# A change to a kernel

A Trainium2 kernel in Tile for eight cores. Each change is traced through the code before it is run; then its result is given, and at the end why.

## The inputs

From the reference program:

~~~python
kernel_name = 'mk_seq_postln_d1_jaxref_r8_7fd003'
~~~

The reference program's inputs, by name, type and shape, before any split over the cores:

~~~text
L0_attn_x: bfloat16 [8, 256, 128]
L0_ffn_wqkv: bfloat16 [2, 128, 1536]
L0_ffn_q_scale: bfloat16 [2, 64]
L0_ffn_k_scale: bfloat16 [2, 64]
L0_ffn_wo: bfloat16 [2, 512, 128]
L0_ffn_ln_g: bfloat16 [2, 128]
L0_ffn_ln_b: bfloat16 [2, 128]
L0_ffn_w1: bfloat16 [2, 128, 682]
L0_ffn_b1: bfloat16 [2, 682]
L0_ffn_w2: bfloat16 [2, 341, 128]
L0_ffn_b2: bfloat16 [2, 128]
~~~

## The kernel

This version passes the check below.

~~~python
import math
from contextlib import ExitStack
import ml_dtypes
import numpy as np
import concourse.bass as bass
from concourse import mybir
F32 = mybir.dt.float32
BF = mybir.dt.bfloat16
ALU = mybir.AluOpType
ACT = mybir.ActivationFunctionType
AX = mybir.AxisListType
NEG = -1.0e30
LN_EPS = 1e-5
SS_SCALE = float(2.0**20)
R_BACK = float(2.0**10)
R_CLIP = 1e12 / R_BACK
LN_EXP_SET = "natural_log_exp_and_others"
GELU_SET = "gelu_and_others"
CT1 = 136
def input_shard_spec():
    return {"L0_attn_x": (("core_a", "core_b", "hbm"), None, None)}
def _consts():
    p = np.arange(128)
    ident = np.eye(128, dtype=np.float32)
    m0 = np.where((p[None, :] <= p[:, None]) & (p[:, None] - p[None, :] <= 64), 0.0, NEG)
    m1 = np.full((128, 128), NEG)
    for q in range(64):
        for c in range(64):
            if c <= q:
                m1[q, c] = 0.0
                m1[64 + q, 64 + c] = 0.0
            if c >= q:
                m1[q, 64 + c] = 0.0
                m1[64 + q, c] = 0.0
    cen = ident - 1.0 / 128.0
    ones_mean = np.full((128, 128), 1.0 / 128.0)
    mask4 = np.zeros((128, 4))
    mask4[p, (p // 8) % 4] = 1.0
    ind = np.zeros((128, 2))
    ind[:64, 0] = 1.0
    ind[64:, 1] = 1.0
    one = np.ones((128, 2))
    pack = [ident, mask4, ind, one, m0, m0.T, m1, m1.T, cen, ones_mean, 2 * ident]
    names = ["ident", "mask4", "ind", "one", "m0", "mt0", "m1", "mt1", "cen", "mean", "two"]
    offs, o = {}, 0
    for n, a in zip(names, pack):
        offs[n] = (o, a.shape[1])
        o += a.shape[1]
    arr = np.concatenate(pack, axis=1).astype(ml_dtypes.bfloat16)
    n = 256
    dh = 64
    half = np.arange(0, dh, 2, dtype=np.float64)
    inv = 1.0 / 10000.0 ** (half / dh)
    t = np.arange(n, dtype=np.float64)
    fr = t[:, None] * inv[None, :]
    base = (half + 0.4 * dh) / (1.4 * dh)
    sc = base[None, :] ** ((t - n // 2) / 32.0)[:, None]
    cos, sin = np.cos(fr), np.sin(fr)
    tab = np.zeros((2, 128, 2, 2, 64))
    for s, f in ((0, sc * 8.0), (1, 1.0 / sc)):
        f = f * R_BACK
        c2 = np.concatenate([cos * f, cos * f], axis=1)
        s2 = np.concatenate([sin * f, -sin * f], axis=1)
        tab[:, :, 0, s, :] = c2.reshape(2, 128, 64)
        tab[:, :, 1, s, :] = s2.reshape(2, 128, 64)
    tab = tab.transpose(1, 0, 2, 3, 4).reshape(128, 512).astype(np.float32)
    return arr, offs, tab
def kernel(tc, ins, outs):
    nc = tc.nc
    E = mybir.EngineType
    with ExitStack() as st:
        sb = st.enter_context(tc.tile_pool(name="sb", bufs=1))
        wk = st.enter_context(tc.tile_pool(name="wk", bufs=2))
        ps = st.enter_context(tc.tile_pool(name="ps", bufs=8, space=bass.MemoryType.PSUM))
        st.enter_context(tc.manual_schedule(engines={E.PE, E.Activation, E.DVE, E.Pool, E.SP}))
        _body(tc, nc, sb, wk, ps, ins, outs)
def _body(tc, nc, sb, wk, ps, ins, outs):
    x_in = ins["L0_attn_x"]
    wqkv_in, wo_in = ins["L0_ffn_wqkv"], ins["L0_ffn_wo"]
    w1_in, w2_in = ins["L0_ffn_w1"], ins["L0_ffn_w2"]
    carr, offs, tabarr = _consts()
    cdram = nc.inline_tensor(carr, name="consts_bf")
    tdram = nc.inline_tensor(tabarr, name="rope_tab")
    def bank(shape, dt=F32):
        return ps.tile(shape, dt, name="bank")
    V, S, G, T = nc.vector, nc.scalar, nc.gpsimd, nc.tensor
    mm = T.matmul
    acc = dict(start=False, stop=True, skip_group_check=True)
    ct1 = sb.tile([128, CT1], BF, name="ct1")
    ct2 = sb.tile([128, carr.shape[1] - CT1], BF, name="ct2")
    xt = sb.tile([128, 2, 128], BF, name="xt")
    nc.scalar.dma_start(out=ct1[:], in_=cdram[:, 0:CT1])
    nc.sync.dma_start(out=xt[:], in_=x_in[0].rearrange("(p two) d -> p two d", two=2))
    S.preload_act_table_set(LN_EXP_SET)
    def C(n):
        o, w = offs[n]
        return ct1[:, o : o + w] if o < CT1 else ct2[:, o - CT1 : o - CT1 + w]
    ident = C("ident")
    W, WO, W1, W2 = [], [], [], []
    for l in range(2):
        W.append(sb.tile([128, 3, 8, 64], BF, name=f"wqkv{l}"))
        WO.append(sb.tile([128, 4, 128], BF, name=f"wo{l}"))
        W1.append(sb.tile([128, 2, 384], BF, name=f"w1_{l}"))
        W2.append(sb.tile([128, 3, 128], BF, name=f"w2_{l}"))
    tabf = sb.tile([128, 512], F32, name="tabf")
    qsk = sb.tile([128, 2, 2, 64], BF, name="qsk")
    lnr = sb.tile([4, 128], BF, name="lnr")
    b1r = sb.tile([1, 2, 2, 384], BF, name="b1r")
    b2r = sb.tile([1, 2, 128], BF, name="b2r")
    onesz = sb.tile([1, 257], BF, name="onesz")
    xv = sb.tile([128, 16, 9], BF, name="xv")
    H = [sb.tile([128, 257], BF, name=f"h{l}") for l in range(2)]
    OT = [sb.tile([128, 4, 257], BF, name=f"ot{l}") for l in range(2)]
    U = [sb.tile([128, 3, 257], BF, name=f"u{l}") for l in range(2)]
    epst = sb.tile([128, 1], F32, name="epst")
    V.memset(epst[:], LN_EPS)
    mhalf = sb.tile([128, 1], F32, name="mhalf")
    V.memset(mhalf[:], -0.5)
    G.memset(xv[:], 1.0)
    G.memset(onesz[:], 1.0)
    G.memset(onesz[:, 0:1], 0.0)
    G.memset(H[0][:, 0:1], 0.0)
    G.memset(b1r[:, :, :, 341:384], 0.0)
    for l in range(2):
        G.memset(W1[l][:, :, 341:384], 0.0)
        G.memset(W2[l][:, 2, :], 0.0)
        G.memset(OT[l][:, :, 0:1], 0.0)
        G.memset(U[l][:, :, 0:1], 0.0)
    nc.sync.dma_start(out=tabf[:], in_=tdram[:, :])
    for s, nm in ((0, "L0_ffn_q_scale"), (1, "L0_ffn_k_scale")):
        nc.sync.dma_start(out=qsk[:, :, s, :], in_=ins[nm][:, :].unsqueeze(0).to_broadcast([128, 2, 64]))
    nc.sync.dma_start(out=W[0][:].rearrange("p s h d -> p (s h d)"), in_=wqkv_in[0])
    nc.sync.dma_start(out=ct2[:], in_=cdram[:, CT1:])
    for l in range(2):
        if l:
            nc.sync.dma_start(out=W[l][:].rearrange("p s h d -> p (s h d)"), in_=wqkv_in[l])
        for g in range(2):
            nc.sync.dma_start(
                out=WO[l][64 * g : 64 * g + 64, :, :],
                in_=wo_in[l, 256 * g : 256 * g + 256, :].rearrange("(i d) m -> d i m", d=64),
            )
        nc.sync.dma_start(out=W1[l][:, :, 0:341], in_=w1_in[l].rearrange("p (s c) -> p s c", s=2))
        if not l:
            nc.sync.dma_start(out=lnr[0:2, :], in_=ins["L0_ffn_ln_g"][:, :])
            nc.sync.dma_start(out=lnr[2:4, :], in_=ins["L0_ffn_ln_b"][:, :])
            nc.sync.dma_start(
                out=b1r[:, :, :, 0:341], in_=ins["L0_ffn_b1"][:, :].rearrange("l (s c) -> l s c", s=2).unsqueeze(0)
            )
            nc.sync.dma_start(out=b2r[:], in_=ins["L0_ffn_b2"][:, :].unsqueeze(0))
        nc.sync.dma_start(out=W2[l][:, 0:2, :], in_=w2_in[l, 0:256, :].rearrange("(c p) m -> p c m", p=128))
        nc.sync.dma_start(out=W2[l][0:85, 2, :], in_=w2_in[l, 256:341, :])
    def ln_tok(src_ap, out_ap, tag):
        stt = wk.tile([128, 6], F32, name="bst_" + tag)
        V.bn_stats(stt[:], src_ap)
        mv = wk.tile([128, 2], F32, name="bmv_" + tag)
        V.bn_aggr(mv[:], stt[:])
        r = wk.tile([128, 1], F32, name="rs_" + tag)
        if tag == "z":
            ve = wk.tile([128, 1], F32, name="ve_" + tag)
            G.tensor_tensor(ve[:], mv[:, 1:2], epst[:], op=ALU.add)
            G.tensor_tensor(r[:], ve[:], mhalf[:], op=ALU.pow)
        else:
            lv = wk.tile([128, 1], F32, name="lv_" + tag)
            S.activation(lv[:], mv[:, 1:2], ACT.Ln, bias=epst[:])
            S.activation(r[:], lv[:], ACT.Exp, scale=-0.5)
        V.tensor_scalar(out_ap, src_ap, mv[:, 0:1], r[:], op0=ALU.subtract, op1=ALU.mult)
    x0 = sb.tile([128, 2, 128], BF, name="x0")
    xTs = sb.tile([128, 128], BF, name="xTs")
    xm4 = sb.tile([128, 4, 128], BF, name="xm4")
    pxT = [bank([128, 128]), bank([128, 128])]
    for b in pxT:
        mm(b[:], xt[:, 0, :], ident, start=True, stop=True)
    S.activation(xTs[:], pxT[0][:], ACT.Copy)
    V.tensor_tensor(
        xm4[:],
        pxT[1][:].unsqueeze(1).to_broadcast([128, 4, 128]),
        C("mask4").unsqueeze(2).to_broadcast([128, 4, 128]),
        op=ALU.mult,
    )
    S.activation(xv[:, :, 0:8], xt[:, 0, :].rearrange("p (h e) -> p h e", h=16), ACT.Copy)
    sc0 = 1.0 / math.sqrt(8.0)
    negm0 = sb.tile([128, 16], BF, name="negm0")
    P0 = sb.tile([128, 16, 64], BF, name="P0")
    sbk = []
    for rg in range(4):
        b = bank([128, 4, 64])
        sbk.append(b)
        r = slice(32 * rg, 32 * rg + 32)
        for sg in range(2):
            c = slice(64 * sg, 64 * sg + 64)
            mm(b[c, :, :], xTs[r, c], xm4[r, :, c], start=True, stop=True, tile_position=(32 * rg, 64 * sg))
    po = bank([128, 16, 9])
    for rg in range(4):
        V.tensor_reduce(negm0[:, 4 * rg : 4 * rg + 4], sbk[rg][:], axis=AX.X, op=ALU.max, negate=True)
    ln_tok(xt[:, 1, :], x0[:, 1, :], "a")
    def s0_max(rg):
        for sg in range(2):
            c = slice(64 * sg, 64 * sg + 64)
            for j in range(4):
                k = 4 * rg + j
                mm(sbk[rg][c, j, :], negm0[c, k : k + 1].to_broadcast([64, 64]), ident[c, c], **acc)
        S.activation(P0[:, 4 * rg : 4 * rg + 4, :], sbk[rg][:], ACT.Exp, scale=sc0)
    def s0_pv(rg):
        for h in range(4 * rg, 4 * rg + 4):
            for sg in range(2):
                c = slice(64 * sg, 64 * sg + 64)
                mm(po[c, h, :], P0[c, h, :], xv[c, h, :], start=True, stop=True)
    s0_max(0)
    s0_max(1)
    for rg in range(4):
        if rg + 2 < 4:
            s0_max(rg + 2)
        s0_pv(rg)
    rd0 = sb.tile([128, 16], F32, name="rd0")
    V.reciprocal(rd0[:], po[:, :, 8])
    a0 = sb.tile([128, 16, 8], F32, name="a0")
    V.tensor_tensor(a0[:], po[:, :, 0:8], rd0[:].unsqueeze(2).to_broadcast([128, 16, 8]), op=ALU.mult)
    r0 = sb.tile([128, 128], F32, name="r0")
    V.tensor_tensor(r0[:], a0[:].rearrange("p h e -> p (h e)"), xt[:, 0, :], op=ALU.add)
    ln_tok(r0[:], x0[:, 0, :], "b")
    X0T = sb.tile([128, 256], BF, name="X0T")
    pT0 = [bank([128, 2, 128]), bank([128, 2, 128])]
    for b in pT0:
        for par in (1, 0):
            mm(b[:, par, :], x0[:, par, :], ident, start=True, stop=True)
    pv = [b[:].rearrange("p r i -> p i r") for b in pT0]
    S.activation(H[0][0:64, 0:256].rearrange("p (i r) -> p i r", r=2), pv[0][0:64], ACT.Copy)
    V.tensor_copy(H[0][64:128, 1:257].rearrange("p (i r) -> p i r", r=2), pv[1][64:128])
    S.activation(X0T[:].rearrange("p (i r) -> p i r", r=2), pv[0], ACT.Copy)
    lnc = sb.tile([128, 4], F32, name="lnc")
    lbc = sb.tile([128, 2], BF, name="lbc")
    tab, WOC = [None] * 2, [None] * 2
    def prep_tab(l):
        tb = sb.tile([128, 2, 2, 8, 64], BF, name=f"tab{l}")
        tab[l] = tb
        for t in range(2):
            for ab in range(2):
                o = 128 * (2 * t + ab)
                G.tensor_tensor(
                    tb[:, t, ab].rearrange("p (i s) d -> p i (s d)", s=2),
                    tabf[:, o : o + 128].unsqueeze(1).to_broadcast([128, 4, 128]),
                    qsk[:, l, :, :].rearrange("p s d -> p (s d)").unsqueeze(1).to_broadcast([128, 4, 128]),
                    op=ALU.mult,
                )
    def prep_ln():
        plc = bank([128, 4])
        mm(plc[:], lnr[:], ident[0:4, 0:4], start=True, stop=True)
        V.tensor_copy(lnc[:], plc[:])
        V.tensor_copy(lbc[:], plc[:, 2:4])
    def prep_wo(l):
        rs = sb.tile([128, 8], F32, name=f"wors{l}")
        V.tensor_reduce(rs[:], WO[l][:].rearrange("p i (f m) -> p (i f) m", f=2), axis=AX.X, op=ALU.add)
        V.tensor_scalar(rs[:], rs[:], -1.0 / 128.0, None, op0=ALU.mult)
        woc = sb.tile([128, 4, 2, 128], BF, name=f"woc{l}")
        rsv = rs[:].rearrange("p (i f) -> p i f", f=2)
        for f in range(2):
            same = slice(64 * f, 64 * f + 64)
            other = slice(64 - 64 * f, 128 - 64 * f)
            sbc = rsv[:, :, f : f + 1].to_broadcast([128, 4, 64])
            G.tensor_tensor(woc[:, :, f, same], WO[l][:, :, same], sbc, op=ALU.add)
            G.tensor_copy(woc[:, :, f, other], sbc)
        WOC[l] = woc
    QK, VT = {}, {}
    def attention(l, t):
        Hl, Wl, tb = H[l], W[l], tab[l]
        c0 = 128 * t
        hT = Hl[:, c0 : c0 + 128]
        AB = wk.tile([128, 2, 4, 2, 2, 64], BF, name="AB")
        sqs, pqks = [], []
        for g in range(2):
            pqT = bank([128, 4, 128])
            for c in range(4):
                s, h = c % 2, 4 * g + 2 * (c // 2)
                mm(pqT[:, c, :], Wl[:, s, h : h + 2, :].rearrange("p h d -> p (h d)"), hT, start=True, stop=True)
            sq = wk.tile([128, 4, 128], BF, name=f"sq{g}")
            S.activation(sq[:], pqT[:], ACT.Square)
            sqs.append(sq)
        yield
        pss = bank([128, 16])
        for g in range(2):
            pqk = bank([128, 8, 64])
            mm(
                pqk[:].rearrange("p (h s) d -> p h s d", s=2),
                hT,
                Wl[:, 0:2, 4 * g : 4 * g + 4, :].rearrange("p s h d -> p h s d"),
                start=True,
                stop=True,
            )
            for c in range(4):
                k = 8 * g + 4 * (c // 2) + c % 2
                mm(pss[:, k : k + 3 : 2], sqs[g][:, c, :], C("ind"), start=True, stop=True)
            lns = wk.tile([128, 8], F32, name="lns")
            S.activation(lns[:], pss[:, 8 * g : 8 * g + 8], ACT.Ln, scale=SS_SCALE)
            rr = wk.tile([128, 8], F32, name="rr")
            S.activation(rr[:], lns[:], ACT.Exp, scale=-0.5)
            qn = wk.tile([128, 8, 64], BF, name="qn")
            V.scalar_tensor_tensor(
                qn[:], rr[:].unsqueeze(2).to_broadcast([128, 8, 64]), R_CLIP, pqk[:], op0=ALU.min, op1=ALU.mult
            )
            A = AB[:, 0, :, :, g, :].rearrange("p i s d -> p (i s) d")
            B = AB[:, 1, :, :, g, :].rearrange("p i s (f e) -> p (i s) f e", f=2)
            V.tensor_tensor(A, qn[:], tb[:, t, 0], op=ALU.mult)
            for f in range(2):
                es, eo = slice(32 * f, 32 * f + 32), 1 - f
                V.tensor_tensor(B[:, :, eo, :], qn[:, :, es], tb[:, t, 1, :, es], op=ALU.mult)
            yield
        pvv = bank([128, 512])
        mm(pvv[:], hT, Wl[:, 2, :, :], start=True, stop=True)
        v = wk.tile([128, 8, 64], BF, name=f"v{t}")
        S.activation(v[:].rearrange("p h d -> p (h d)"), pvv[:], ACT.Copy)
        VT[t] = v
        if t == 1:
            pvm = bank([128, 512])
            mm(pvm[0:64, :], Hl[:, 128:192], Wl[:, 2, :, :], start=True, stop=True)
            mm(pvm[64:128, :], Hl[:, 64:128], Wl[:, 2, :, :], start=True, stop=True)
            vm = wk.tile([128, 8, 64], BF, name="vmix")
            S.activation(vm[:].rearrange("p h d -> p (h d)"), pvm[:], ACT.Copy)
        yield
        qk = wk.tile([128, 4, 2, 128], BF, name=f"qk{t}")
        QK[t] = qk
        for hf in range(2):
            pr = bank([128, 2, 2, 128])
            for ii in range(2):
                i = 2 * hf + ii
                for s in range(2):
                    mm(pr[:, ii, s, :], AB[:, 0, i, s].rearrange("p g d -> p (g d)"), ident, start=True, stop=False)
                    mm(pr[:, ii, s, :], AB[:, 1, i, s].rearrange("p g d -> p (g d)"), ident, start=False, stop=True)
            S.activation(qk[:, 2 * hf : 2 * hf + 2, :, :], pr[:], ACT.Copy)
        yield
        k0 = QK[0]
        mS, mT = (C("m0"), C("mt0")) if t == 0 else (C("m1"), C("mt1"))
        negm = wk.tile([128, 8], BF, name="negm")
        pSs = []
        for g in range(2):
            pS = bank([128, 4, 128])
            mm(pS[:], ident, mS.unsqueeze(1).to_broadcast([128, 4, 128]), start=True, stop=True)
            pSs.append(pS)
        for g in range(2):
            gr = slice(64 * g, 64 * g + 64)
            pS = pSs[g]
            for i in range(4):
                if t == 0:
                    mm(pS[:, i, :], qk[gr, i, 0, :], qk[gr, i, 1, :], **acc)
                else:
                    mm(pS[:, i, 0:64], qk[gr, i, 0, :], qk[gr, i, 1, 0:64], **acc)
                    mm(pS[0:64, i, 64:128], qk[gr, i, 0, 0:64], k0[gr, i, 1, 64:128], **acc)
                    mm(pS[64:128, i, 64:128], qk[gr, i, 0, 64:128], qk[gr, i, 1, 64:128], **acc)
            V.tensor_reduce(negm[:, 4 * g : 4 * g + 4], pS[:], axis=AX.X, op=ALU.max, negate=True)
        pSTs = []
        for g in range(2):
            pST = bank([128, 4, 128])
            mm(pST[:], ident, mT.unsqueeze(1).to_broadcast([128, 4, 128]), start=True, stop=True)
            pSTs.append(pST)
        for g in range(2):
            gr = slice(64 * g, 64 * g + 64)
            pST = pSTs[g]
            for i in range(4):
                if t == 0:
                    mm(pST[:, i, :], qk[gr, i, 1, :], qk[gr, i, 0, :], **acc)
                else:
                    mm(pST[0:64, i, :], qk[gr, i, 1, 0:64], qk[gr, i, 0, :], **acc)
                    mm(pST[64:128, i, 0:64], k0[gr, i, 1, 64:128], qk[gr, i, 0, 0:64], **acc)
                    mm(pST[64:128, i, 64:128], qk[gr, i, 1, 64:128], qk[gr, i, 0, 64:128], **acc)
        yield
        PT = []
        for g in range(2):
            for i in range(4):
                k = 4 * g + i
                mm(pSTs[g][:, i, :], negm[:, k : k + 1].to_broadcast([128, 128]), ident, **acc)
            pt = wk.tile([128, 4, 128], BF, name=f"pt{g}")
            S.activation(pt[:], pSTs[g][:], ACT.Exp)
            PT.append(pt)
        yield
        pd = bank([128, 8])
        pn = bank([128, 4, 128])
        for g in range(2):
            gr = slice(64 * g, 64 * g + 64)
            for i in range(4):
                mm(pd[:, 4 * g + i : 4 * g + i + 1], PT[g][:, i, :], C("one")[:, 0:1], start=True, stop=True)
            for i in range(4):
                h = 4 * g + i
                if t == 0:
                    mm(pn[gr, i, :], v[:, h, :], PT[g][:, i, :], start=True, stop=True)
                else:
                    mm(pn[gr, i, 0:64], vm[:, h, :], PT[g][:, i, 0:64], start=True, stop=True)
                    mm(pn[gr, i, 64:128], v[:, h, :], PT[g][:, i, 64:128], start=True, stop=True)
        rd = wk.tile([128, 8], BF, name="rd")
        with nc.allow_low_precision(reason="softmax denominators multiply bf16 values"):
            V.reciprocal(rd[:], pd[:])
        nsb = wk.tile([128, 4, 128], BF, name="nsb")
        S.activation(nsb[:], pn[:], ACT.Copy)
        pR = bank([128, 4, 128])
        for g in range(2):
            for i in range(4):
                k = 4 * g + i
                mm(pR[64 * g : 64 * g + 64, i, :], rd[:, k : k + 1].to_broadcast([128, 64]), ident, start=True, stop=True)
        V.tensor_tensor(OT[l][:, :, 1 + c0 : 129 + c0], nsb[:], pR[:], op=ALU.mult)
        yield
    PGA = {}
    def ffn_bias(l, t):
        pg = bank([128, 3, 128])
        pa = bank([128, 3, 128])
        for pp, s in ((pg, 1), (pa, 0)):
            for c in range(3):
                cs = slice(128 * c, 128 * c + 128)
                mm(pp[:, c, :], b1r[0:1, l, s, cs], onesz[0:1, 1:129], start=(c == 0), stop=True, skip_group_check=True)
                mm(pp[:, c, :], W1[l][:, s, cs], lbc[:, l : l + 1].to_broadcast([128, 128]), **acc)
        PGA[t] = pg, pa
    def ffn_a(l, t):
        c0 = 128 * t
        ph = bank([128, 128])
        mm(ph[:], C("cen"), H[l][:, c0 : c0 + 128], start=True, stop=False)
        for f in range(2):
            o = c0 + 1 - f
            for i in range(4):
                mm(ph[:], WOC[l][:, i, f, :], OT[l][:, i, o : o + 128], start=False, stop=(f == 1 and i == 3))
        sq = wk.tile([128, 128], BF, name="hsq")
        S.activation(sq[:], ph[:], ACT.Square)
        pvr = bank([128, 128])
        mm(pvr[:], C("mean"), sq[:], start=True, stop=True)
        lv = wk.tile([128, 128], F32, name="hlv")
        S.activation(lv[:], pvr[:], ACT.Ln, bias=epst[:])
        r = wk.tile([128, 128], F32, name="hrs")
        S.activation(r[:], lv[:], ACT.Exp, scale=-0.5)
        hn = wk.tile([128, 128], BF, name="hn")
        V.scalar_tensor_tensor(hn[:], ph[:], lnc[:, l : l + 1], r[:], op0=ALU.mult, op1=ALU.mult)
        yield
        pg, pa = PGA[t]
        for pp, s in ((pg, 1), (pa, 0)):
            for c in range(3):
                mm(pp[:, c, :], W1[l][:, s, 128 * c : 128 * c + 128], hn[:], **acc)
    def ffn_b(l, t):
        pg, pa = PGA[t]
        c0 = 128 * t
        gl = wk.tile([128, 3, 128], BF, name="gl")
        S.activation(gl[:], pg[:], ACT.Gelu)
        V.tensor_tensor(U[l][:, :, 1 + c0 : 129 + c0], pa[:], gl[:], op=ALU.mult)
    def next_h(l, t):
        c0 = 128 * t
        ph = bank([128, 128])
        mm(ph[:], ident, H[l][:, c0 : c0 + 128], start=True, stop=True)
        for f in range(2):
            rows = slice(64 * f, 64 * f + 64)
            o = c0 + 1 - f
            mm(ph[rows, :], b2r[0:1, l, rows], onesz[0:1, o : o + 128], **acc)
            for i in range(4):
                mm(ph[rows, :], WO[l][:, i, rows], OT[l][:, i, o : o + 128], **acc)
            for c in range(3):
                mm(ph[rows, :], W2[l][:, c, rows], U[l][:, c, o : o + 128], **acc)
        V.tensor_copy(H[l + 1][:, c0 : c0 + 128], ph[:])
    mine = sb.tile([128, 2, 128], BF, name="mine")
    def final_a(t):
        c = slice(1 + 128 * t, 129 + 128 * t)
        pz = bank([128, 128])
        mm(pz[:], X0T[:, 128 * t : 128 * t + 128], C("two"), start=True, stop=False)
        for l in range(2):
            mm(pz[:], onesz[0:1, 1:129], b2r[0:1, l, :], start=False, stop=False)
            for i in range(4):
                mm(pz[:], OT[l][:, i, c], WO[l][:, i, :], start=False, stop=False)
        for k in range(3):
            mm(pz[:], U[0][:, k, c], W2[0][:, k, :], start=False, stop=False)
        return pz
    def final_b(t, pz):
        c = slice(1 + 128 * t, 129 + 128 * t)
        for k in range(3):
            mm(pz[:], U[1][:, k, c], W2[1][:, k, :], start=False, stop=(k == 2))
        ln_tok(pz[:], mine[:, t, :], "z")
    def interleave(a, b, skew):
        ga, gb = [a, b]
        n = 0
        da = db = False
        while not (da and db):
            if not da:
                da = next(ga, "end") == "end"
            if n >= skew and not db:
                db = next(gb, "end") == "end"
            n += 1
    prep_tab(0)
    prep_wo(0)
    prep_tab(1)
    prep_wo(1)
    prep_ln()
    for l in range(2):
        interleave(attention(l, 0), attention(l, 1), 2)
        fa = [ffn_a(l, t) for t in range(2)]
        for t in range(2):
            ffn_bias(l, t)
            next(fa[t])
        S.preload_act_table_set(GELU_SET)
        for t in range(2):
            next(fa[t], None)
            ffn_b(l, t)
        if l == 0:
            S.preload_act_table_set(LN_EXP_SET)
            for t in range(2):
                next_h(l, t)
        else:
            pz = [final_a(t) for t in range(2)]
            for t in range(2):
                final_b(t, pz[t])
    every = sb.tile([128, 8, 2, 128], BF, name="every")
    with tc.collective(replica_groups=[list(range(8))], shared_outs=[every[:]], sems=1) as cc:
        (recv,) = cc.sems
        cc.remote_dma_broadcast_einops(
            every[:].rearrange("p r t d -> p r (t d)"),
            mine[:].rearrange("p t d -> p (t d)"),
            remote_sem=recv,
            repeat="R p f -> S p R f",
        )
        cc.wait_inc(recv, 16, acquire=[every[:]])
    o = outs[0]
    for t in range(2):
        eng = nc.sync if t == 0 else nc.scalar
        eng.dma_start(
            out=o[:, 128 * t : 128 * t + 128, :].rearrange("r p d -> p r d"),
            in_=every[:, :, t, :],
        )
~~~

## The check

Each version is built for the chip and then run in the instruction-level simulator with its race detector on. The run must end, and the outputs must be finite and agree with the reference within bounds. A version can fail by a data race, a semaphore race, a deadlock, NaN or inf, wrong values, a read of memory that it has not written, or a refusal by the build. The simulator fills memory that was never written with NaN and refuses most reads of bytes that still belong to an earlier tile. Tile gives a tile its slot at its first write; tiles of one tag take their slots in the order in which the code first writes them, while other ready work may be reordered; a deadlock over slots is found when the kernel is built.

## Change 1, to the kernel above

~~~diff
--- before.py
+++ after.py
@@ -40,8 +40,11 @@
     ind[:64, 0] = 1.0
     ind[64:, 1] = 1.0
     one = np.ones((128, 2))
-    pack = [ident, mask4, ind, one, m0, m0.T, m1, m1.T, cen, ones_mean, 2 * ident]
-    names = ["ident", "mask4", "ind", "one", "m0", "mt0", "m1", "mt1", "cen", "mean", "two"]
+    itop, ibot = ident.copy(), ident.copy()
+    itop[64:] = 0.0
+    ibot[:64] = 0.0
+    pack = [ident, mask4, ind, one, m0, m0.T, m1, m1.T, cen, ones_mean, itop, ibot]
+    names = ["ident", "mask4", "ind", "one", "m0", "mt0", "m1", "mt1", "cen", "mean", "itop", "ibot"]
     offs, o = {}, 0
     for n, a in zip(names, pack):
         offs[n] = (o, a.shape[1])
@@ -106,8 +109,9 @@
     qsk = sb.tile([128, 2, 2, 64], BF, name="qsk")
     lnr = sb.tile([4, 128], BF, name="lnr")
     b1r = sb.tile([1, 2, 2, 384], BF, name="b1r")
-    b2r = sb.tile([1, 2, 128], BF, name="b2r")
-    onesz = sb.tile([1, 257], BF, name="onesz")
+    b2r = sb.tile([2, 2, 128], BF, name="b2r")
+    b2f = sb.tile([1, 128], BF, name="b2f")
+    onesz = sb.tile([2, 257], BF, name="onesz")
     xv = sb.tile([128, 16, 9], BF, name="xv")
     H = [sb.tile([128, 257], BF, name=f"h{l}") for l in range(2)]
     OT = [sb.tile([128, 4, 257], BF, name=f"ot{l}") for l in range(2)]
@@ -119,7 +123,10 @@
     G.memset(xv[:], 1.0)
     G.memset(onesz[:], 1.0)
     G.memset(onesz[:, 0:1], 0.0)
+    G.memset(onesz[0:1, 0:1], 1.0)
+    G.memset(b2r[:], 0.0)
     G.memset(H[0][:, 0:1], 0.0)
+    G.memset(H[0][0:64, 256:257], 0.0)
     G.memset(b1r[:, :, :, 341:384], 0.0)
     for l in range(2):
         G.memset(W1[l][:, :, 341:384], 0.0)
@@ -146,7 +153,10 @@
             nc.sync.dma_start(
                 out=b1r[:, :, :, 0:341], in_=ins["L0_ffn_b1"][:, :].rearrange("l (s c) -> l s c", s=2).unsqueeze(0)
             )
-            nc.sync.dma_start(out=b2r[:], in_=ins["L0_ffn_b2"][:, :].unsqueeze(0))
+            for f in range(2):
+                fs = slice(64 * f, 64 * f + 64)
+                nc.sync.dma_start(out=b2r[f : f + 1, :, fs], in_=ins["L0_ffn_b2"][:, fs].unsqueeze(0))
+            nc.sync.dma_start(out=b2f[:], in_=ins["L0_ffn_b2"][1:2, :])
         nc.sync.dma_start(out=W2[l][:, 0:2, :], in_=w2_in[l, 0:256, :].rearrange("(c p) m -> p c m", p=128))
         nc.sync.dma_start(out=W2[l][0:85, 2, :], in_=w2_in[l, 256:341, :])
     def ln_tok(src_ap, out_ap, tag):
@@ -164,6 +174,12 @@
             S.activation(lv[:], mv[:, 1:2], ACT.Ln, bias=epst[:])
             S.activation(r[:], lv[:], ACT.Exp, scale=-0.5)
         V.tensor_scalar(out_ap, src_ap, mv[:, 0:1], r[:], op0=ALU.subtract, op1=ALU.mult)
+    RS = [None, None]
+    def prep_rs(l):
+        rs = sb.tile([128, 8], F32, name=f"wors{l}")
+        V.tensor_reduce(rs[:], WO[l][:].rearrange("p i (f m) -> p (i f) m", f=2), axis=AX.X, op=ALU.add)
+        V.tensor_scalar(rs[:], rs[:], -1.0 / 128.0, None, op0=ALU.mult)
+        RS[l] = rs
     x0 = sb.tile([128, 2, 128], BF, name="x0")
     xTs = sb.tile([128, 128], BF, name="xTs")
     xm4 = sb.tile([128, 4, 128], BF, name="xm4")
@@ -192,7 +208,6 @@
     po = bank([128, 16, 9])
     for rg in range(4):
         V.tensor_reduce(negm0[:, 4 * rg : 4 * rg + 4], sbk[rg][:], axis=AX.X, op=ALU.max, negate=True)
-    ln_tok(xt[:, 1, :], x0[:, 1, :], "a")
     def s0_max(rg):
         for sg in range(2):
             c = slice(64 * sg, 64 * sg + 64)
@@ -211,6 +226,8 @@
         if rg + 2 < 4:
             s0_max(rg + 2)
         s0_pv(rg)
+    ln_tok(xt[:, 1, :], x0[:, 1, :], "a")
+    prep_rs(0)
     rd0 = sb.tile([128, 16], F32, name="rd0")
     V.reciprocal(rd0[:], po[:, :, 8])
     a0 = sb.tile([128, 16, 8], F32, name="a0")
@@ -218,7 +235,6 @@
     r0 = sb.tile([128, 128], F32, name="r0")
     V.tensor_tensor(r0[:], a0[:].rearrange("p h e -> p (h e)"), xt[:, 0, :], op=ALU.add)
     ln_tok(r0[:], x0[:, 0, :], "b")
-    X0T = sb.tile([128, 256], BF, name="X0T")
     pT0 = [bank([128, 2, 128]), bank([128, 2, 128])]
     for b in pT0:
         for par in (1, 0):
@@ -226,10 +242,9 @@
     pv = [b[:].rearrange("p r i -> p i r") for b in pT0]
     S.activation(H[0][0:64, 0:256].rearrange("p (i r) -> p i r", r=2), pv[0][0:64], ACT.Copy)
     V.tensor_copy(H[0][64:128, 1:257].rearrange("p (i r) -> p i r", r=2), pv[1][64:128])
-    S.activation(X0T[:].rearrange("p (i r) -> p i r", r=2), pv[0], ACT.Copy)
     lnc = sb.tile([128, 4], F32, name="lnc")
     lbc = sb.tile([128, 2], BF, name="lbc")
-    tab, WOC = [None] * 2, [None] * 2
+    tab, WOC, B1C = [None] * 2, [None] * 2, [None] * 2
     def prep_tab(l):
         tb = sb.tile([128, 2, 2, 8, 64], BF, name=f"tab{l}")
         tab[l] = tb
@@ -248,11 +263,8 @@
         V.tensor_copy(lnc[:], plc[:])
         V.tensor_copy(lbc[:], plc[:, 2:4])
     def prep_wo(l):
-        rs = sb.tile([128, 8], F32, name=f"wors{l}")
-        V.tensor_reduce(rs[:], WO[l][:].rearrange("p i (f m) -> p (i f) m", f=2), axis=AX.X, op=ALU.add)
-        V.tensor_scalar(rs[:], rs[:], -1.0 / 128.0, None, op0=ALU.mult)
         woc = sb.tile([128, 4, 2, 128], BF, name=f"woc{l}")
-        rsv = rs[:].rearrange("p (i f) -> p i f", f=2)
+        rsv = RS[l][:].rearrange("p (i f) -> p i f", f=2)
         for f in range(2):
             same = slice(64 * f, 64 * f + 64)
             other = slice(64 - 64 * f, 128 - 64 * f)
@@ -260,6 +272,17 @@
             G.tensor_tensor(woc[:, :, f, same], WO[l][:, :, same], sbc, op=ALU.add)
             G.tensor_copy(woc[:, :, f, other], sbc)
         WOC[l] = woc
+    def prep_bias(l):
+        pb = bank([128, 6])
+        for s in range(2):
+            for c in range(3):
+                k = 3 * s + c
+                cs = slice(128 * c, 128 * c + 128)
+                mm(pb[:, k : k + 1], b1r[0:1, l, s, cs], onesz[0:1, 1:2], start=(k == 0), stop=True, skip_group_check=True)
+                mm(pb[:, k : k + 1], W1[l][:, s, cs], lbc[:, l : l + 1], **acc)
+        b1c = sb.tile([128, 6], BF, name=f"b1c{l}")
+        V.tensor_copy(b1c[:], pb[:])
+        B1C[l] = b1c
     QK, VT = {}, {}
     def attention(l, t):
         Hl, Wl, tb = H[l], W[l], tab[l]
@@ -335,32 +358,33 @@
             pS = bank([128, 4, 128])
             mm(pS[:], ident, mS.unsqueeze(1).to_broadcast([128, 4, 128]), start=True, stop=True)
             pSs.append(pS)
-        for g in range(2):
-            gr = slice(64 * g, 64 * g + 64)
+        grs = [slice(0, 64), slice(64, 128)]
+        for i in range(4):
+            for g, gr in enumerate(grs):
+                mm(pSs[g][:, i, 0:64], qk[gr, i, 0, :], qk[gr, i, 1, 0:64], **acc)
+            for g, gr in enumerate(grs):
+                if t == 1:
+                    mm(pSs[g][0:64, i, 64:128], qk[gr, i, 0, 0:64], k0[gr, i, 1, 64:128], **acc)
+                mm(pSs[g][64:128, i, 64:128], qk[gr, i, 0, 64:128], qk[gr, i, 1, 64:128], **acc)
+        for g in range(2):
             pS = pSs[g]
-            for i in range(4):
-                if t == 0:
-                    mm(pS[:, i, :], qk[gr, i, 0, :], qk[gr, i, 1, :], **acc)
-                else:
-                    mm(pS[:, i, 0:64], qk[gr, i, 0, :], qk[gr, i, 1, 0:64], **acc)
-                    mm(pS[0:64, i, 64:128], qk[gr, i, 0, 0:64], k0[gr, i, 1, 64:128], **acc)
-                    mm(pS[64:128, i, 64:128], qk[gr, i, 0, 64:128], qk[gr, i, 1, 64:128], **acc)
             V.tensor_reduce(negm[:, 4 * g : 4 * g + 4], pS[:], axis=AX.X, op=ALU.max, negate=True)
         pSTs = []
         for g in range(2):
             pST = bank([128, 4, 128])
             mm(pST[:], ident, mT.unsqueeze(1).to_broadcast([128, 4, 128]), start=True, stop=True)
             pSTs.append(pST)
-        for g in range(2):
-            gr = slice(64 * g, 64 * g + 64)
-            pST = pSTs[g]
-            for i in range(4):
-                if t == 0:
-                    mm(pST[:, i, :], qk[gr, i, 1, :], qk[gr, i, 0, :], **acc)
-                else:
-                    mm(pST[0:64, i, :], qk[gr, i, 1, 0:64], qk[gr, i, 0, :], **acc)
-                    mm(pST[64:128, i, 0:64], k0[gr, i, 1, 64:128], qk[gr, i, 0, 0:64], **acc)
-                    mm(pST[64:128, i, 64:128], qk[gr, i, 1, 64:128], qk[gr, i, 0, 64:128], **acc)
+        for i in range(4):
+            if t == 0:
+                for g, gr in enumerate(grs):
+                    mm(pSTs[g][0:64, i, :], qk[gr, i, 1, 0:64], qk[gr, i, 0, :], **acc)
+                    mm(pSTs[g][64:128, i, 64:128], qk[gr, i, 1, 64:128], qk[gr, i, 0, 64:128], **acc)
+            else:
+                for g, gr in enumerate(grs):
+                    mm(pSTs[g][0:64, i, :], qk[gr, i, 1, 0:64], qk[gr, i, 0, :], **acc)
+                    mm(pSTs[g][64:128, i, 0:64], k0[gr, i, 1, 64:128], qk[gr, i, 0, 0:64], **acc)
+                for g, gr in enumerate(grs):
+                    mm(pSTs[g][64:128, i, 64:128], qk[gr, i, 1, 64:128], qk[gr, i, 0, 64:128], **acc)
         yield
         PT = []
         for g in range(2):
@@ -374,15 +398,18 @@
         pd = bank([128, 8])
         pn = bank([128, 4, 128])
         for g in range(2):
-            gr = slice(64 * g, 64 * g + 64)
             for i in range(4):
                 mm(pd[:, 4 * g + i : 4 * g + i + 1], PT[g][:, i, :], C("one")[:, 0:1], start=True, stop=True)
-            for i in range(4):
+        for i in range(4):
+            for g, gr in enumerate(grs):
                 h = 4 * g + i
                 if t == 0:
                     mm(pn[gr, i, :], v[:, h, :], PT[g][:, i, :], start=True, stop=True)
                 else:
                     mm(pn[gr, i, 0:64], vm[:, h, :], PT[g][:, i, 0:64], start=True, stop=True)
+            if t == 1:
+                for g, gr in enumerate(grs):
+                    h = 4 * g + i
                     mm(pn[gr, i, 64:128], v[:, h, :], PT[g][:, i, 64:128], start=True, stop=True)
         rd = wk.tile([128, 8], BF, name="rd")
         with nc.allow_low_precision(reason="softmax denominators multiply bf16 values"):
@@ -390,22 +417,13 @@
         nsb = wk.tile([128, 4, 128], BF, name="nsb")
         S.activation(nsb[:], pn[:], ACT.Copy)
         pR = bank([128, 4, 128])
-        for g in range(2):
-            for i in range(4):
+        for i in range(4):
+            for g in range(2):
                 k = 4 * g + i
                 mm(pR[64 * g : 64 * g + 64, i, :], rd[:, k : k + 1].to_broadcast([128, 64]), ident, start=True, stop=True)
         V.tensor_tensor(OT[l][:, :, 1 + c0 : 129 + c0], nsb[:], pR[:], op=ALU.mult)
         yield
     PGA = {}
-    def ffn_bias(l, t):
-        pg = bank([128, 3, 128])
-        pa = bank([128, 3, 128])
-        for pp, s in ((pg, 1), (pa, 0)):
-            for c in range(3):
-                cs = slice(128 * c, 128 * c + 128)
-                mm(pp[:, c, :], b1r[0:1, l, s, cs], onesz[0:1, 1:129], start=(c == 0), stop=True, skip_group_check=True)
-                mm(pp[:, c, :], W1[l][:, s, cs], lbc[:, l : l + 1].to_broadcast([128, 128]), **acc)
-        PGA[t] = pg, pa
     def ffn_a(l, t):
         c0 = 128 * t
         ph = bank([128, 128])
@@ -418,6 +436,11 @@
         S.activation(sq[:], ph[:], ACT.Square)
         pvr = bank([128, 128])
         mm(pvr[:], C("mean"), sq[:], start=True, stop=True)
+        pg = bank([128, 3, 128])
+        pa = bank([128, 3, 128])
+        for pp, s in ((pg, 1), (pa, 0)):
+            mm(pp[:], ident, B1C[l][:, 3 * s : 3 * s + 3].unsqueeze(2).to_broadcast([128, 3, 128]), start=True, stop=True)
+        PGA[t] = pg, pa
         lv = wk.tile([128, 128], F32, name="hlv")
         S.activation(lv[:], pvr[:], ACT.Ln, bias=epst[:])
         r = wk.tile([128, 128], F32, name="hrs")
@@ -425,79 +448,81 @@
         hn = wk.tile([128, 128], BF, name="hn")
         V.scalar_tensor_tensor(hn[:], ph[:], lnc[:, l : l + 1], r[:], op0=ALU.mult, op1=ALU.mult)
         yield
-        pg, pa = PGA[t]
         for pp, s in ((pg, 1), (pa, 0)):
             for c in range(3):
                 mm(pp[:, c, :], W1[l][:, s, 128 * c : 128 * c + 128], hn[:], **acc)
-    def ffn_b(l, t):
-        pg, pa = PGA[t]
-        c0 = 128 * t
         gl = wk.tile([128, 3, 128], BF, name="gl")
         S.activation(gl[:], pg[:], ACT.Gelu)
         V.tensor_tensor(U[l][:, :, 1 + c0 : 129 + c0], pa[:], gl[:], op=ALU.mult)
-    def next_h(l, t):
+    def next_a(l, t):
         c0 = 128 * t
-        ph = bank([128, 128])
-        mm(ph[:], ident, H[l][:, c0 : c0 + 128], start=True, stop=True)
-        for f in range(2):
-            rows = slice(64 * f, 64 * f + 64)
-            o = c0 + 1 - f
-            mm(ph[rows, :], b2r[0:1, l, rows], onesz[0:1, o : o + 128], **acc)
-            for i in range(4):
-                mm(ph[rows, :], WO[l][:, i, rows], OT[l][:, i, o : o + 128], **acc)
-            for c in range(3):
-                mm(ph[rows, :], W2[l][:, c, rows], U[l][:, c, o : o + 128], **acc)
-        V.tensor_copy(H[l + 1][:, c0 : c0 + 128], ph[:])
+        n = 128 + t
+        ph = bank([128, 129])
+        mm(ph[:, 0:n], ident, H[l][:, c0 : c0 + n], start=True, stop=True)
+        mm(ph[:, 0:n], b2r[:, l, :], onesz[:, c0 : c0 + n], **acc)
+        for i in range(4):
+            for f in range(2):
+                rows = slice(64 * f, 64 * f + 64)
+                o = c0 + 1 - f
+                m = 128 + t * f
+                mm(ph[rows, 0:m], WO[l][:, i, rows], OT[l][:, i, o : o + m], **acc)
+        return ph
+    def next_b(l, t, ph):
+        c0 = 128 * t
+        n = 128 + t
+        for c in range(3):
+            for f in range(2):
+                rows = slice(64 * f, 64 * f + 64)
+                o = c0 + 1 - f
+                m = 128 + t * f
+                mm(ph[rows, 0:m], W2[l][:, c, rows], U[l][:, c, o : o + m], **acc)
+        V.tensor_copy(H[l + 1][:, c0 : c0 + n], ph[:, 0:n])
     mine = sb.tile([128, 2, 128], BF, name="mine")
     def final_a(t):
         c = slice(1 + 128 * t, 129 + 128 * t)
         pz = bank([128, 128])
-        mm(pz[:], X0T[:, 128 * t : 128 * t + 128], C("two"), start=True, stop=False)
-        for l in range(2):
-            mm(pz[:], onesz[0:1, 1:129], b2r[0:1, l, :], start=False, stop=False)
-            for i in range(4):
-                mm(pz[:], OT[l][:, i, c], WO[l][:, i, :], start=False, stop=False)
-        for k in range(3):
-            mm(pz[:], U[0][:, k, c], W2[0][:, k, :], start=False, stop=False)
+        mm(pz[:], onesz[0:1, 1:129], b2f[:], start=True, stop=True)
+        for hh in H:
+            mm(pz[:], hh[:, 128 * t : 128 * t + 128], C("itop"), **acc)
+            mm(pz[:], hh[:, c], C("ibot"), **acc)
+        for i in range(4):
+            mm(pz[:], OT[1][:, i, c], WO[1][:, i, :], **acc)
         return pz
     def final_b(t, pz):
         c = slice(1 + 128 * t, 129 + 128 * t)
         for k in range(3):
-            mm(pz[:], U[1][:, k, c], W2[1][:, k, :], start=False, stop=(k == 2))
+            mm(pz[:], U[1][:, k, c], W2[1][:, k, :], **acc)
         ln_tok(pz[:], mine[:, t, :], "z")
-    def interleave(a, b, skew):
-        ga, gb = [a, b]
-        n = 0
-        da = db = False
-        while not (da and db):
-            if not da:
-                da = next(ga, "end") == "end"
-            if n >= skew and not db:
-                db = next(gb, "end") == "end"
-            n += 1
     prep_tab(0)
+    prep_ln()
     prep_wo(0)
-    prep_tab(1)
-    prep_wo(1)
-    prep_ln()
     for l in range(2):
-        interleave(attention(l, 0), attention(l, 1), 2)
-        fa = [ffn_a(l, t) for t in range(2)]
-        for t in range(2):
-            ffn_bias(l, t)
-            next(fa[t])
+        ga = [attention(l, 0), attention(l, 1)]
+        fa = [ffn_a(l, 0), ffn_a(l, 1)]
+        for t in (0, 0, 0, 1, 0, 1, 0, 1, 0, 1, 0, 1):
+            next(ga[t])
+        if l == 0:
+            prep_rs(1)
+            prep_bias(0)
+            prep_tab(1)
+            prep_wo(1)
+        for t in (0, 1, 1):
+            next(ga[t])
+        next(fa[0])
+        next(ga[1])
+        next(fa[1])
         S.preload_act_table_set(GELU_SET)
+        nx = [next_a(l, t) if l == 0 else final_a(t) for t in range(2)]
         for t in range(2):
             next(fa[t], None)
-            ffn_b(l, t)
         if l == 0:
             S.preload_act_table_set(LN_EXP_SET)
             for t in range(2):
-                next_h(l, t)
+                next_b(l, t, nx[t])
+            prep_bias(1)
         else:
-            pz = [final_a(t) for t in range(2)]
             for t in range(2):
-                final_b(t, pz[t])
+                final_b(t, nx[t])
     every = sb.tile([128, 8, 2, 128], BF, name="every")
     with tc.collective(replica_groups=[list(range(8))], shared_outs=[every[:]], sems=1) as cc:
         (recv,) = cc.sems
~~~

### Trace

1. Hunks, in order.
   - Constants: `two` becomes `itop`, `ibot`.
   - `b2r` is now [2,2,128] and `onesz` [2,257]; `b2f` [1,128] is new.
   - New memsets cover `onesz[0:1, 0:1]`, `b2r` and `H[0][0:64, 256:257]`; the b2 DMA is split by half.
   - `prep_rs` is taken out of `prep_wo`; `ln_tok` "a" moves after the stage-0 PV; `X0T` is removed.
   - `prep_bias`/`B1C` replace `ffn_bias`.
   - Score, PV and pR matmuls are reordered, with t=0 score quadrants dropped.
   - `ffn_a` allocates `pg`, `pa`; `ffn_b` folds into it; `next_h` splits into `next_a`/`next_b` with 129 columns at t=1.
   - `final_a` is rebuilt from `H`; the driver loop is unrolled by hand.

2. Constants. Widths up to `one` are 128+4+2+2 = 136 = `CT1`, so `ct1` is unchanged. `ct2` gains 128 bf16, 256 bytes per partition. `C("two")` had one use, in the removed line of `final_a`, and `X0T` likewise.

3. Bias rows. `onesz` row 0 becomes all ones; row 1 is 0 at column 0 and ones elsewhere. `b2r` is zeroed, then row f receives features 64f..64f+63 through a [1,2,64] DMA on each side. `mm(ph[:, 0:n], b2r[:, l, :], onesz[:, c0 : c0 + n])` therefore adds b2 to rows 0–63 everywhere and to rows 64–127 except at column 0. The old code did the same with offset `o`. Partition starts for engine operands are 0; partition 1 is started only by a DMA.

4. Does `H` hold finite data wherever `final_a` reads? Rows 0–63 hold token j at column j, and rows 64–127 hold token j-1. The slice `hh[:, 128t:128t+128]` with `itop` and `hh[:, c]` with `ibot` both select tokens 128t..128t+127. Zero weights would still spread a NaN, so each unused half matters.
   - `H[0]`: rows 64+ at column 0 are memset; rows 0–63 at column 256 get the new memset; rows 64+ at column 256 come from the copy to `1:257`.
   - `H[1]`: t=0 writes columns 0..127 and t=1 writes 128..256, since n=129. Its rows 0–63 at column 256 are 0 + b2, finite.
   
   All 257 columns exist before layer 1.

5. Algebra of the last sum. H1 = x0 + b2_0 + OT0·WO0 + U0·W2_0, so H0 + H1 + `b2f` (b2 row 1) + OT1·WO1 + U1·W2_1 equals the old 2·x0 expression. `H[1]` is bf16, one extra rounding of about 2^-9 relative ahead of a layer norm whose output is itself bf16. That costs accuracy of the output's own order. The bounds are not printed.

6. Accumulation bits in `ph`. The first matmul, `start=True`, writes 128 rows × n columns, setting every bit used later. For t=1, f=1: m=129, o=128, reading `OT` columns 128..256 of 257. For f=0: m=128, o=129, again ending at 256. `pz` starts with a K=1 matmul over all 128×128, then only `**acc`. A `pb` group clears the bank at k=0; for k=1..5 the first write finds clear bits and overwrites, and the W1 matmul then adds, as the Trainium skill's PSUM page describes for groups on disjoint columns.

7. `B1C` index: k = 3s+c; `ffn_a` takes columns 3:6 for `pg` (s=1) and 0:3 for `pa` (s=0). The identity matmul writes 384 fp32 columns, within a 512-column bank. Padding rows are zero through the `b1r` and `W1` memsets. `prep_bias(0)` runs after `prep_ln` and before `next(fa[0])`; `prep_bias(1)` ends the l=0 pass.

8. Dropped quadrants at t=0. Rows 0–63 × keys 64–127 of `pS` keep only the mask. `m0` needs key ≤ query, so that block is all -1e30. In `pST`, keys 64–127 × queries 0–63 is its transpose. Both were written by the mask matmul; the exponential gives 0. The t=1 pieces are the same set, reordered.

9. Could interleaved g matmuls collide in PSUM? K=64 matmuls in row tile g write only `pSs[g]` or `pSTs[g]`, and two live tiles never share a bank. In `pn`, `pR` and `ph` the halves are different column tiles with K=128, on disjoint partitions, which the PSUM page allows in one bank. In `pn` and `pR` each `start=True` clears only the quadrants written, and nothing there accumulates afterwards.

10. Generator trips. `attention` has eight yields: one after `sq`, two inside g, then v, qk, scores, exp and output. The tuple of twelve holds seven 0s and five 1s; `(0, 1, 1)` makes 8 and 7; `next(ga[1])` makes 8. No StopIteration arises. `fa[0]` starts after `ga[0]`'s eighth step and reads `OT` columns 0..128, which t=0 and the memset wrote. `fa[1]` follows `ga[1]`'s eighth. `QK[0]` is set at step 5 of `ga[0]`, before step 6 of `ga[1]`.

11. Slots, eight banks. Across attention yields only `pss` or two `pSTs` stay live, and the largest single step takes four. After `next(fa[0])`, `pg0`, `pa0` live; `pd`, `pn`, `pR` make 5; `fa[1]` makes 2+4 = 6; then two `nx` tiles with four `pg`/`pa` make 6. Would strict rotation put `pa1` on `pg0`'s slot? `pa1` is the eighth tile after `pg0`, and `pg0` is read only later, so rotation would deadlock. Allocation draws on a free pool, however, where `ph0` and `pvr0` are already released, so a slot exists. In `wk`, `hn` has two live tiles for two buffers.

12. Engine order. `prep_rs(0)` reads `WO[0]`, whose DMA is issued earlier in code; `prep_wo` uses `RS[l]` after it. `next_a` needs `OT` and `H` but not `U`, so placing it ahead of the W1 matmuls forms no cycle. Gelu runs after its preload, and the exp set is reloaded before layer 1; the final norm uses Pool's `pow`. Moved "a" uses Ln/Exp in the loaded set, before `pT0` reads `x0`.

13. No fault was found. The riskiest new access is `final_a`'s column-256 read, closed by `G.memset(H[0][0:64, 256:257], 0.0)` together with `n = 128 + t`. Remaining doubt lies in bank-slot handling around `pa1` and the extra bf16 rounding. A pass is expected.

Verdict before the run: it passes the check (chance of passing: 87 in 100).

### Result

The version passed the check.

## Why change 1 passed

A near version failed with a data race:

~~~text
concourse.bass_interp.WorkerRaceCondition: Worker process crashed during simulation: 1 (exit code 1), 2 (exit code 1), 3 (exit code 1), 4 (exit code 1), 5 (exit code 1), 6 (exit code 1), 7 (exit code 1), 8 (exit code 1)
[cut]
~~~

From that version to this one:

~~~diff
--- before.py
+++ after.py
@@ -41,6 +41,9 @@
     ind[64:, 1] = 1.0
     one = np.ones((128, 2))
-    pack = [ident, mask4, ind, one, m0, m0.T, m1, m1.T, cen, ones_mean]
-    names = ["ident", "mask4", "ind", "one", "m0", "mt0", "m1", "mt1", "cen", "mean"]
+    itop, ibot = ident.copy(), ident.copy()
+    itop[64:] = 0.0
+    ibot[:64] = 0.0
+    pack = [ident, mask4, ind, one, m0, m0.T, m1, m1.T, cen, ones_mean, itop, ibot]
+    names = ["ident", "mask4", "ind", "one", "m0", "mt0", "m1", "mt1", "cen", "mean", "itop", "ibot"]
     offs, o = {}, 0
     for n, a in zip(names, pack):
@@ -481,7 +484,6 @@
         mm(pz[:], onesz[0:1, 1:129], b2f[:], start=True, stop=True)
         for hh in H:
-            mm(pz[:], hh[0:64, 128 * t : 128 * t + 128], ident[0:64, :], **acc)
-        for hh in H:
-            mm(pz[:], hh[64:128, c], ident[64:128, :], **acc)
+            mm(pz[:], hh[:, 128 * t : 128 * t + 128], C("itop"), **acc)
+            mm(pz[:], hh[:, c], C("ibot"), **acc)
         for i in range(4):
             mm(pz[:], OT[1][:, i, c], WO[1][:, i, :], **acc)
~~~

The near version differs in `final_a`, where the two halves of `H` need different column offsets but add into one tile, `pz`. The passing lines `mm(pz[:], hh[:, 128 * t : 128 * t + 128], C("itop"), **acc)` and `mm(pz[:], hh[:, c], C("ibot"), **acc)` contract all 128 rows. Zeros in `itop` and `ibot` choose the half, so each matmul uses every row group.

The near version chose the half by slicing: `hh[0:64, ...]` against `ident[0:64, :]`, then `hh[64:128, c]` against `ident[64:128, :]`. Those are K=64 matmuls in disjoint row tiles, both writing all 128 partitions of one `pz` bank. The deciding rule is a skill page's: matmuls of different row tiles can run together and must not write the same bank × quadrant at once; software must keep them apart.

The message, a `WorkerRaceCondition` from all eight workers, is cut and names no pair. The second top-half matmul against the first bottom-half one is the likely pair, since besides the constants only these lines differ.

Full-height operands bring finite data from the unused half as a requirement, met at column 256 by `G.memset(H[0][0:64, 256:257], 0.0)` and `n = 128 + t`, and at column 0 by `G.memset(H[0][:, 0:1], 0.0)` and the t=0 write of `H[1]`.

The trace in hindsight. Step 9 came nearest: it stated that row tile g writes only its own `pSs[g]` or `pSTs[g]`, and that halves in `pn`, `pR` and `ph` are column tiles. It did not take the question to `pz`, the bank where the near version raced. Step 4 checked the column-256 data and step 13 called that read the riskiest new access; that is a real condition and is closed, but the full 128-row contraction was never named as what keeps row tiles apart.

Step 5 left the bounds open and step 11 rested on free-pool slot choice. The pass settles both for this check: the extra bf16 rounding fits and the build found no slot deadlock. A chip run: not run.

To carry over. When a change accumulates partition halves into one PSUM tile, check whether the matmuls slice the contraction rows into different row tiles on the same quadrants; a full-height operand with zeros avoids that, provided the unused half is finite.
